# A change to a kernel

A Trainium2 kernel in raw Bass. Each change is traced through the code before it is run; then its result is given, and at the end why.

## The inputs

From the reference program:

~~~python
kernel_name = 'mk_vit_tower_postln_d1_tok_img256_r4_991035'
~~~

The reference program's inputs, by name, type and shape:

~~~text
x: float32 [16, 3, 128, 128]
L0_tok_conv_w: float32 [64, 3, 16, 16]
L0_tok_conv_b: float32 [64]
L0_tok_ln_w: float32 [64]
L0_tok_ln_b: float32 [64]
L0_tok_qkv_w: float32 [192, 64]
L0_tok_qkv_b: float32 [192]
L0_tok_proj_w: float32 [64, 64]
L0_tok_proj_b: float32 [64]
L0_tok_ff_w1: float32 [256, 64]
L0_tok_ff_b1: float32 [256]
L0_tok_ff_w2: float32 [64, 256]
L0_tok_ff_b2: float32 [64]
L0_attn_Wq: float32 [64, 64]
L0_attn_bq: float32 [64]
L0_attn_Wk: float32 [64, 64]
L0_attn_bk: float32 [64]
L0_attn_Wv: float32 [64, 64]
L0_attn_bv: float32 [64]
L0_attn_beta: float32 [2]
L0_ffn_ln1_w: float32 [64]
L0_ffn_ln2_w: float32 [64]
L0_ffn_wq: float32 [64, 64]
L0_ffn_wk: float32 [32, 64]
L0_ffn_wv: float32 [32, 64]
L0_ffn_wo: float32 [64, 64]
L0_ffn_router_w: float32 [8, 64]
L0_ffn_w1: float32 [8, 170, 64]
L0_ffn_w2: float32 [8, 64, 170]
L0_ffn_w3: float32 [8, 170, 64]
~~~

## The kernel

This version passes the check below. Parts that the changes do not touch are left out, as marked.

~~~python
import math
from contextlib import ExitStack
import concourse.bass as bass
from concourse import mybir
ALU = mybir.AluOpType
ACT = mybir.ActivationFunctionType
AX = mybir.AxisListType.X
F32 = mybir.dt.float32
F32R = mybir.dt.float32r
BF16 = mybir.dt.bfloat16
P = 128
B, C, IMG, PATCH = 16, 3, 128, 16
GRID = IMG // PATCH
N = GRID * GRID
D = 64
HALF = 64
COLS = B * N * D // P
HC = COLS // 2
KCH = C * PATCH * PATCH // P
W8 = B // 2
HEADS, HD = 8, 8
SLOTS = HEADS // 2
FF = 256
FH, FHD, FKV = 4, 16, 2
NE, HID = 8, 170
REST = HID - P
PER_REST = P // REST
RESTS = -(-NE // PER_REST)
CH = RESTS + NE
UPBUF = 3
def experts_of(chunk):
    if chunk < RESTS:
        return range(chunk * PER_REST, min((chunk + 1) * PER_REST, NE))
    return range(chunk - RESTS, chunk - RESTS + 1)
DOWN_AT = [D * n for n in range(CH + 1)]
EPS = 1e-5
EPS_RMS = 1e-6
XW = 2 * COLS + D
PAIR = 4 * HC
PACK_A = dict(ident=P, conv_b=1, centring=P, pos=N, ln_w=1, ln_b=1, ln2=1)
PACK_B = dict(ff1=FF, ff1_b=2, ff2=2 * D, ff2_b=1, wq=P, wk=P, wv=P, proj=P, bq=2, bk=1, bv=1, bp=1,
              slot_mask=SLOTS, group_mask=2)
PACK_C = dict(aqk=P, av=P, centring=P, abq=1, abk=1, abv=D, beta=2, cosines=2 * N,
              fq=P, fq_turned=P, fk=P, fk_turned=P, fv=2 * FKV * FHD, fo=P, router=NE, rope_cos=N, rope_sin=N,
              causal=2 * N, fhead_mask=FH // 2, rank=NE, ln1=1, pick=2 * NE, pick_rest=2 * RESTS * PER_REST)
PACK_D = dict(up=2 * CH * P)
PACK_E = dict(down=DOWN_AT[CH])
def width(pack):
    return sum(pack.values())
def columns(pack, name):
    at = 0
    for key, n in pack.items():
        if key == name:
            return slice(at, at + n)
        at += n
    raise KeyError(name)
def build(nc, x0, x0_last, x1, pack_a, pack_b, pack_c, pack_d, pack_e, out):
    with ExitStack() as ctx:
        def sb(name, shape, dt=F32):
            return ctx.enter_context(nc.sbuf_tensor(name, shape, dt))
        made = {}
        def sem(name):
            if name not in made:
                made[name] = ctx.enter_context(nc.semaphore(name))
            return made[name]
        idle_bf = sb("idle_bf", [P, 512], BF16)
        PS = ctx.enter_context(nc.psum_tensor("PS", [P, 8, 512], F32))
        A = sb("pack_a_sb", [P, width(PACK_A)])
# ... lines 69 to 74 left out
        def a(name):
            return A[:, columns(PACK_A, name)]
        def b(name):
            return Bp[:, columns(PACK_B, name)]
        def c(name):
            return Cp[:, columns(PACK_C, name)]
# ... lines 81 to 122 left out
        on = s2[:, :].rearrange("q (w d) -> q w d", d=D)
# ... lines 124 to 166 left out
        CONSTS = (1.0, EPS, EPS_RMS, EPS_RMS * EPS, -1.0)
        def const(value):
            n = CONSTS.index(value)
            return consts[:, n:n + 1]
        values_and_centring = Cp[:, columns(PACK_C, "av").start:columns(PACK_C, "centring").stop]
        PAIR_BANKS = (2, 6)
        QK2_BANKS = (4, 5)
        def two_products(g, k):
            return PS[:, PAIR_BANKS[g]:PAIR_BANKS[g] + 2, 0:HC].rearrange("q s (u k d) -> q u s k d", u=2, k=2)[:, :, :, k]
        def by_block(t, g):
            return half(t, g).rearrange("q (u s d) -> q u s d", u=2, s=2)
        ident_r = sb("ident_r", [P, P], F32R)
        bias_parts = sb("bias_parts", [P, 2, N], F32R)
        def tiles(t):
            return t[:, :].rearrange("q (t d) -> q t d", d=D)
        def half(t, g):
            return t[:, g * HC:(g + 1) * HC]
        def vo_part(h2, p, g):
            return vo[HALF * h2:HALF * h2 + HALF, p, 4 * g:4 * g + 4, :, h2, 0:HD]
        def vo3_part(h2, p, g):
            return vo3[HALF * h2:HALF * h2 + HALF, p, 4 * g:4 * g + 4, :, h2, 0:FHD]
        SCORE_BANKS = (6, 2)
        TURNED_BANKS = ((1, 4), (3, 7))
        UP_BANKS = ((2, 6), (1, 3), (0, 5))
        DOWN_BANKS = (4, 3, 0, 5, 4, 3, 0, 5)
        REST_SPREAD_BANKS = (0, 5, 2, 6, 1, 3)
        LOGITS_BANK = 4
        ROUTED_BANK = 7
        SPREAD_BANKS = (7, 1, 7, 1, 2, 6, 1, 6)
        FINAL_BANKS = (2, 6)
        REST_BANKS = (4, 7)
        HIGH_AFTER = 3
        PARTS_AT = 6
        ROUTE_AT = 7
        ROUTE_TURN = 2 * CH - 1
        CENTRED_BANKS = (6, 7)
        TURNED_PAIR_BANKS = (2, 6)
        TURNED2_BANKS = (0, 1)
        QKV_AT = (((0, 0), (1, 0), (4, 0)), ((1, 0), (5, HC), (5, 0)))
# ... lines 206 to 227 left out
        def _(pe):
            mm, tp = nc.tensor.matmul, nc.tensor.transpose
            ident = a("ident")
            def stay_awake(n, bank, cols=512):
                for _ in range(n):
                    mm(PS[:, bank, 0:cols], idle_bf[:, 0:P], idle_bf[:, 0:cols], start=True, stop=True)
# ... lines 234 to 252 left out
            def centre_embedding(g):
                pe.wait_ge(sem(f"emb_ready{g}"), 1)
                for u in (2 * g, 2 * g + 1):
                    t = mm(PS[:, CENTRED_BANKS[g], (u % 2) * P:(u % 2 + 1) * P], emb[:, u * P:(u + 1) * P], a("centring"),
                           start=True, stop=True)
                t.then_inc(sem("emb_centred"), 1)
            def turn_embedding(g):
                pe.wait_ge(sem("ln0_normed"), g + 1)
                for u in (2 * g, 2 * g + 1):
                    t = tp(PS[:, 4 + g, (u % 2) * P:(u % 2 + 1) * P], normed[:, u * P:(u + 1) * P], ident)
                t.then_inc(sem("emb_turned"), 1)
            def ffn_up(name, src, u_banks, g):
                pe.wait_ge(sem(name + "_in"), g + 1)
                for m in range(2):
                    for s in range(2):
                        r = slice(HALF * s, HALF * s + HALF)
                        t = mm(PS[:, u_banks[g] + s, m * HC:(m + 1) * HC], b("ff1")[r, m * P:(m + 1) * P],
                               src[r, g * HC:(g + 1) * HC], start=True, stop=True)
                t.then_inc(sem(name + "_up"), 1)
            def ffn_down(name, g, bank):
                for m in range(2):
                    pe.wait_ge(sem(name + "_gelu"), 2 * g + m + 1)
                    for s in range(2):
                        r = slice(HALF * s, HALF * s + HALF)
                        t = mm(PS[r, bank, 0:HC], b("ff2")[:, m * D:(m + 1) * D],
                               hidden[:, m, s, g * HC:(g + 1) * HC], start=(m == 0), stop=(m == 1))
                t.then_inc(sem(name + "_down"), 1)
            def values(src, w, wide, bank, g):
                for u in (2 * g, 2 * g + 1):
                    at = (u % 2) * 2 * wide
                    t = mm(PS[:, bank, at:at + 2 * wide], src[:, u * P:(u + 1) * P], w, start=True, stop=True)
                return t
            def keys1(g):
                k_bank, k_at = QKV_AT[g][1]
                pe.wait_ge(sem("f1_ready"), g + 1)
                mm(PS[:, k_bank, k_at:k_at + HC], b("wk"), half(f1, g), start=True, stop=True).then_inc(sem("k1_mm"), 1)
            def queries1(g):
                q_bank, q_at = QKV_AT[g][0]
                mm(PS[:, q_bank, q_at:q_at + HC], b("wq"), half(f1, g), start=True, stop=True).then_inc(sem("q1_mm"), 1)
            def values1(g):
                values(f1, b("wv"), D, 4 + g, g).then_inc(sem("v1_mm"), 1)
            def scores1(w):
                if w % 4 == 0:
                    pe.wait_ge(sem("q1_act"), w // 4 + 1)
                    pe.wait_ge(sem("k1_act"), w // 4 + 1)
                    pe.wait_ge(sem("k1_dve"), 3 * (w // 4 + 1))
                if w >= 2:
                    pe.wait_ge(sem("att1_shifted"), w - 1)
                for s in range(2):
                    r = slice(HALF * s, HALF * s + HALF)
                    t = mm(PS[:, SCORE_BANKS[w % 2] + s, 0:HC], q_groups[r, w ^ s].rearrange("q h n -> q (h n)"),
                           k_slots[r, w ^ s].rearrange("q h n -> q (h n)"), start=True, stop=True)
                t.then_inc(sem("att1_scores"), 1)
            def turn1(w):
                pe.wait_ge(sem("att1_shifted"), w + 1)
                if w == 1:
                    pe.wait_ge(sem("q1_act"), 2)
                if w >= 2:
                    pe.wait_ge(sem("att1_probs"), w - 1)
                for ch in range(4):
                    t = tp(PS[:, w % 2, ch * P:(ch + 1) * P], shifted[:, w % 2, ch * P:(ch + 1) * P], ident)
                t.then_inc(sem("att1_turned"), 1)
            def mix1(w):
# ... lines 316 to 319 left out
                wide = 2 * (HD + 1)
                for ch in range(4):
                    for s in range(2):
                        of, to = w ^ s, HALF * ((w ^ s) % 2)
                        at = ((w % 4 // 2 * 2 + s) * 4 + ch) * wide
                        col = (2 * s + ch % 2) * P + (ch // 2) * HALF
                        t = mm(PS[to:to + HALF, 4 + w // 4, at:at + wide], probs[:, w % 2, col:col + HALF],
                               vo[:, of % 2, (w // 2) * 2 + s, ch].rearrange("q e d -> q (e d)"), start=True, stop=True)
                t.then_inc(sem("att1_mixed"), 1)
            def mixed_to_features(name, bank, g):
                pe.wait_ge(sem(name + "_divided"), g + 1)
                for k in range(2):
                    t = tp(PS[:, bank, k * P:(k + 1) * P], s2[:, (2 * g + k) * P:(2 * g + k + 1) * P], ident)
                t.then_inc(sem(name + "_back"), 1)
            def project1(g):
                pe.wait_ge(sem("att1_ready"), g + 1)
                mm(PS[:, 2 + g, 0:HC], b("proj"), half(attended, g),
                   start=True, stop=True).then_inc(sem("proj_mm"), 1)
# ... lines 338 to 383 left out
            def open_scores2(g):
                for n in range(2):
                    mm(PS[:, g, 0:HC].rearrange("q (w n) -> q w n", n=N), ident_r[:, :],
                       bias_parts[:, n].unsqueeze(1).to_broadcast([P, 4, N]), start=(n == 0), stop=(n == 1), skip_group_check=True)
# ... lines 388 to 396 left out
            def queries_keys2(g):
                pe.wait_ge(sem("h3_ready"), g + 1)
                for s in range(2):
                    r = slice(HALF * s, HALF * s + HALF)
                    t = mm(PS[:, QK2_BANKS[s], 0:HC], c("aqk")[r], h3[r, g * HC:(g + 1) * HC], start=True, stop=True)
                t.then_inc(sem("qk2_mm"), 1)
            def turn2(g):
                pe.wait_ge(sem("att2_shifted"), g + 1)
                for u in (2 * g, 2 * g + 1):
                    t = tp(PS[:, TURNED2_BANKS[g], (u % 2) * P:(u % 2 + 1) * P], s2_shift[:, u * P:(u + 1) * P], ident)
                t.then_inc(sem("att2_turned"), 1)
            def scores2(g):
                pe.wait_ge(sem("q2_act"), g + 1)
                pe.wait_ge(sem("k2_dve"), g + 1)
                for w in range(4 * g, 4 * g + 4):
                    for s in range(2):
                        r = slice(HALF * s, HALF * s + HALF)
                        t = mm(PS[r, g, (w % 4) * N:(w % 4 + 1) * N], q2[r, w * N:(w + 1) * N],
                               k2[r, w * N:(w + 1) * N], start=False, stop=True, skip_group_check=True)
                t.then_inc(sem("att2_scores"), 1)
            def values2(g):
                for u in (2 * g, 2 * g + 1):
                    for s in range(2):
                        r = slice(HALF * s, HALF * s + HALF)
                        t = mm(PS[:, PAIR_BANKS[g] + s, (u % 2) * P:(u % 2 + 1) * P].rearrange("q (k d) -> q k d", k=2), h3[r, u * P:(u + 1) * P],
                               values_and_centring[r].rearrange("q (k s d) -> q k s d", k=2, s=2)[:, :, s],
                               start=True, stop=True)
                t.then_inc(sem("v2_mm"), 1)
            def mix2(g):
                pe.wait_ge(sem("v2_ready"), g + 1)
                pe.wait_ge(sem("att2_probs"), g + 1)
                for u in (2 * g, 2 * g + 1):
                    for s in range(2):
                        for p in range(2):
                            r = slice(HALF * p, HALF * p + HALF)
                            at = HC + (u % 2) * (D + 1)
                            t = mm(PS[r, PAIR_BANKS[g] + s, at:at + D + 1], p2[r, u, s * HALF:(s + 1) * HALF],
                                   v2[r, 2 * u + s, :], start=True, stop=True)
                t.then_inc(sem("att2_mixed"), 1)
            def open_scores3(i):
                mm(PS[:, 4 * (i // 2) + i % 2, :], ident_bf[:, :], causal_bf[:, :], start=True, stop=True, skip_group_check=True)
# ... lines 438 to 452 left out
            open_scores3(1)
            open_scores3(2)
            stay_awake(2, 5)
            open_scores3(3)
            def turn_h4(g):
                pe.wait_ge(sem("h4n_ready"), g + 1)
                for u in (2 * g, 2 * g + 1):
                    t = tp(PS[:, 3 + 4 * g, (u % 2) * P:(u % 2 + 1) * P], h4n[:, u * P:(u + 1) * P], ident)
                t.then_inc(sem("h4_turned"), 1)
            def values3(g):
                values(h4f, c("fv"), FKV * FHD, 3 + 4 * g, g).then_inc(sem("v3_mm"), 1)
            def turned_pair(g, pair):
                pe.wait_ge(sem("h4f_ready"), g + 1)
                for n, name in enumerate(pair):
                    t = mm(PS[:, TURNED_PAIR_BANKS[pair[0] == "fq"], n * HC:(n + 1) * HC], c(name), half(h4f, g), start=True, stop=True)
                t.then_inc(sem("qk3_mm"), 1)
            turn_h4(0)
            turned_pair(0, ("fk", "fk_turned"))
            turn_h4(1)
            turned_pair(0, ("fq", "fq_turned"))
            pe.wait_ge(sem("rope_k"), 1)
            turned_pair(1, ("fk", "fk_turned"))
            pe.wait_ge(sem("rope_q"), 1)
            turned_pair(1, ("fq", "fq_turned"))
            def scores3(g):
                pe.wait_ge(sem("q3_ready"), g + 1)
                pe.wait_ge(sem("k3_ready"), g + 1)
                for w in range(4 * g, 4 * g + 4):
                    for hg in range(2):
                        for s in range(2):
                            rows = slice(HALF * s + 32 * hg, HALF * s + 32 * hg + 32)
                            t = mm(PS[HALF * s:HALF * s + HALF, 4 * g + hg, (w % 4) * P:(w % 4 + 1) * P],
                                   q3[rows, w * N:(w + 1) * N], k3_heads[rows, w].rearrange("q h n -> q (h n)"),
                                   start=False, stop=True, skip_group_check=True)
                t.then_inc(sem("att3_scores"), 2)
            def turn3(i):
                if i >= 2:
                    pe.wait_ge(sem("att3_probs"), i - 1)
                pe.wait_ge(sem("att3_shifted"), i + 1)
                for n in range(4):
                    t = tp(PS[:, 2 + 4 * (i % 2), n * P:(n + 1) * P], shifted[:, i % 2, n * P:(n + 1) * P], ident)
                t.then_inc(sem("att3_turned"), 1)
            def mix3(i):
                g, ch = i // 2, i % 2
                if ch == 0:
                    pe.wait_ge(sem("v3_ready"), g + 1)
                pe.wait_ge(sem("att3_probs"), i + 1)
                wide = 2 * (FHD + 1)
                for k in range(2):
                    for s in range(2):
                        for p in range(2):
                            of, w = 2 * k + p, 4 * g + 2 * k + p
                            at = ((2 * k + s) * FKV + ch) * wide
                            t = mm(PS[HALF * p:HALF * p + HALF, 3 + 4 * g, at:at + wide],
                                   probs[:, i % 2, of * P + s * HALF:of * P + (s + 1) * HALF],
                                   vo3[:, p, (w // 2) * 2 + s, ch].rearrange("q e d -> q (e d)"), start=True, stop=True)
                t.then_inc(sem("att3_mixed"), 1)
            def open3(g):
                pe.wait_ge(sem("h4_split"), 2 * (g + 1))
                for n in range(2):
                    mm(PS[:, 4 * g, 0:HC], ident_r[:, :], xf[:, g, n], start=(n == 0), stop=(n == 1), skip_group_check=True)
            def output3(g):
                pe.wait_ge(sem("att3_ready"), g + 1)
                for u in (2 * g, 2 * g + 1):
                    t = mm(PS[:, 4 * g, (u % 2) * P:(u % 2 + 1) * P], attended3[:, u * P:(u + 1) * P], c("fo"),
                           start=False, stop=True, skip_group_check=True)
                t.then_inc(sem("fo_mm"), 1)
            def parts_to_features(g):
                pe.wait_ge(sem("parts_ready"), g + 1)
                for s in range(2):
                    for u in (2 * g, 2 * g + 1):
                        t = tp(PS[:, TURNED_BANKS[s][g], (u % 2) * P:(u % 2 + 1) * P], parts[:, 2 * u + s].rearrange("q l d -> q (l d)"), ident)
                t.then_inc(sem("parts_turned"), 1)
            scores3(0)
            values3(0)
            values3(1)
            scores3(1)
            turn3(0)
            turn3(1)
            mix3(0)
            mix3(1)
            turn3(2)
            mixed_to_features("att3", 3, 0)
            open3(0)
            output3(0)
            turn3(3)
            mix3(2)
            open3(1)
            mix3(3)
            stay_awake(2, 1)
            parts_to_features(0)
            mixed_to_features("att3", 7, 1)
            def router_products():
                pe.wait_ge(sem("router_made"), 3)
                for t8 in range(8):
                    u, s = t8 // 2, t8 % 2
                    t = mm(PS[:, LOGITS_BANK, t8 * 2 * NE:(t8 + 1) * 2 * NE], xf[:, u // 2, s, (u % 2) * P:(u % 2 + 1) * P],
                           router_parts[:, :, :].rearrange("q l e -> q (l e)"), start=True, stop=True)
                t.then_inc(sem("logits_mm"), 1)
            def routes_to_rows():
                pe.wait_ge(sem("route_split"), 1)
                for u in range(4):
                    t = tp(PS[:, ROUTED_BANK, u * P:(u + 1) * P], route_parts[:, u].rearrange("q c l k -> q (c l k)"), ident)
                t.then_inc(sem("routes_turned"), 1)
            def half_ready(g):
                pe.wait_ge(sem("xf_ready0"), g + 1)
                pe.wait_ge(sem("xf_ready1"), g + 1)
            pe.wait_ge(sem("up_split"), 2)
            half_ready(0)
            for n in range(2 * CH):
                g, ch = n // CH, n % CH
                if n == 1:
                    output3(1)
# ... lines 566 to 578 left out
                for v in range(2):
                    at = (2 * ch + v) * P
                    up = PS[:, UP_BANKS[n % UPBUF][v], :]
                    mm(up, up_hi[:, at:at + P], moving, start=True, stop=False)
                    mm(up, up_lo[:, at:at + P], moving, start=False, stop=True).then_inc(sem("up_mm"), 1)
            def expert_down(e, bank, tok):
                pe.wait_ge(sem("hh_ready"), CH + RESTS + e + 1)
                ch = RESTS + e
                for s in range(2):
                    t = mm(PS[HALF * s:HALF * s + HALF, bank, tok], down_w[:, DOWN_AT[ch]:DOWN_AT[ch] + D], hh[:, ch, s, tok],
                           start=True, stop=True)
                t.then_inc(sem("down_mm"), 1)
            def rests_down(g):
                tok = slice(g * HC, (g + 1) * HC)
                for ch in range(RESTS):
                    for s in range(2):
                        t = mm(PS[HALF * s:HALF * s + HALF, REST_BANKS[g], tok], down_w[:, DOWN_AT[ch]:DOWN_AT[ch] + D], hh[:, ch, s, tok],
                               start=(ch == 0), stop=(ch == RESTS - 1))
                t.then_inc(sem("rest_mm"), 1)
            def spread_routes(e, group):
                rows = slice(4 * NE * group, 4 * NE * (group + 1))
                mm(PS[:, SPREAD_BANKS[e], :], pick[rows, e, :], route_rows[rows, :], start=True, stop=True)\
                    .then_inc(sem("routes_spread"), 1)
            def spread_rests(t, group):
                rows = slice(4 * NE * group, 4 * NE * (group + 1))
                mm(PS[0:PER_REST * REST, REST_SPREAD_BANKS[t], :], pick_rest[rows, t, :], route_rows[rows, :], start=True, stop=True)\
                    .then_inc(sem("rests_spread"), 1)
            def turn_total(g):
                pe.wait_ge(sem("total_ready"), g + 1)
                for u in (2 * g, 2 * g + 1):
                    t = tp(PS[:, FINAL_BANKS[g], (u % 2) * P:(u % 2 + 1) * P], total[:, u * P:(u + 1) * P], ident)
                t.then_inc(sem("total_turned"), 1)
# ... lines 611 to 654 left out
        def _(act):
            f = nc.scalar.activation
            def bring_table(func):
                f(table_use[:, :], const(1.0), func)
            def roots(name, dst, factor, eps):
                for g in range(2):
                    act.wait_ge(sem(name + "_sq_sum"), g + 1)
                    f(dst[:, 4 * g:4 * g + 4], sq_sums[:, 4 * g:4 * g + 4], ACT.Sqrt, scale=factor, bias=const(eps))\
                        .then_inc(sem(name + "_std"), 1)
            def gelus(name, u_banks, g, between=None):
                act.wait_ge(sem(name + "_up"), g + 1)
                for m in range(2):
                    if m == 1 and between:
                        between()
                    f(hidden[:, m, :, g * HC:(g + 1) * HC],
                      PS[:, u_banks[g]:u_banks[g] + 2, m * HC:(m + 1) * HC],
                      ACT.Gelu_apprx_tanh, bias=b("ff1_b")[:, m:m + 1]).then_inc(sem(name + "_gelu"), 1)
            act.wait_ge(sem("set_up"), 2)
            bring_table(ACT.Sqrt)
            def squares0(g):
                act.wait_ge(sem("emb_centred"), g + 1)
                f(half(squares, g), PS[:, CENTRED_BANKS[g], 0:HC], ACT.Square).then_inc(sem("ln0_squared"), 1)
# ... lines 677 to 687 left out
            def queries1(g):
                act.wait_ge(sem("q1_mm"), g + 1)
                for h in range(2):
                    t = f(q_groups[:, 4 * g:4 * g + 4, h, :], PS[:, QKV_AT[g][0][0], 0:HC].rearrange("q (w n) -> q w n", n=N), ACT.Identity,
                          scale=b("group_mask")[:, h:h + 1], bias=b("bq")[:, h:h + 1])
                t.then_inc(sem("q1_act"), 1)
            def last_slot1(g):
                act.wait_ge(sem("kf_ready"), g + 1)
                f(k_slots[:, 4 * g:4 * g + 4, SLOTS - 1, :], half(kf, g).rearrange("q (w n) -> q w n", n=N), ACT.Copy,
                  scale=b("slot_mask")[:, SLOTS - 1:SLOTS]).then_inc(sem("k1_act"), 1)
            def values1(g):
                act.wait_ge(sem("v1_mm"), g + 1)
                src = PS[HALF:P, 4 + g, 0:HC].rearrange("q (t c e d) -> q t c e d", t=4, c=4, e=2)
                for h2_ in range(2):
                    t = f(vo_part(h2_, 1, g), src[:, :, :, h2_, :], ACT.Copy)
                t.then_inc(sem("v1_act"), 1)
# ... lines 704 to 710 left out
            def attended_copy1(g):
                act.wait_ge(sem("att1_back"), g + 1)
                f(half(attended, g), PS[:, g, 0:HC], ACT.Copy).then_inc(sem("att1_ready"), 1)
# ... lines 714 to 733 left out
            for g in range(2):
                act.wait_ge(sem("qk2_mm"), g + 1)
                for s in range(2):
                    r = slice(HALF * s, HALF * s + HALF)
                    t = f(q2[r, g * HC:(g + 1) * HC], PS[r, QK2_BANKS[s], 0:HC], ACT.Identity, scale=float(D) ** -0.5, bias=q2_bias[r, :])
                t.then_inc(sem("q2_act"), 1)
# ... lines 740 to 746 left out
            for g in range(2):
                if g == 1:
                    act.wait_ge(sem("ln1_in"), 2)
                    f(half(squares, 1), half(sum2, 1), ACT.Square).then_inc(sem("ln1_squared"), 1)
                at = slice(4 * g, 4 * g + 4)
                act.wait_ge(sem("ln1_sq_sum"), g + 1)
                f(std_rms[:, at], sq_sums[:, at], ACT.Sqrt, scale=(1.0 + EPS_RMS) / D, bias=const(EPS_RMS * EPS))\
                    .then_inc(sem("rms1_std"), 1)
            for g in range(2):
                act.wait_ge(sem("h4_turned"), g + 1)
                f(half(h4f, g), PS[:, 3 + 4 * g, 0:HC], ACT.Copy, scale=c("ln1")).then_inc(sem("h4f_ready"), 1)
            for g in range(2):
# ... lines 759 to 762 left out
                t.then_inc(sem("k3_ready"), 1)
                if g == 0:
                    bring_table(ACT.Exp)
            scale3 = float(FHD) ** -0.5
            def values3(g):
                act.wait_ge(sem("v3_mm"), g + 1)
                for h2_ in range(2):
                    for p in range(2):
                        src = PS[HALF * p:HALF * (p + 1), 3 + 4 * g, 0:P].rearrange(
                            "q (t c d) -> q t c d", t=4, c=FKV)
                        t = f(vo3_part(h2_, p, g), src, ACT.Copy)
                t.then_inc(sem("v3_ready"), 1)
            def probabilities3(i):
                act.wait_ge(sem("att3_turned"), i + 1)
                if i >= 2:
                    act.wait_ge(sem("att3_mixed"), i - 1)
                f(probs[:, i % 2, :], PS[:, 2 + 4 * (i % 2), :], ACT.Exp, scale=scale3).then_inc(sem("att3_probs"), 1)
            def attended_copy3(g):
                act.wait_ge(sem("att3_back"), g + 1)
                f(half(attended3, g), PS[:, 3 + 4 * g, 0:HC], ACT.Copy).then_inc(sem("att3_ready"), 1)
            def squares3(g):
                act.wait_ge(sem("fo_mm"), g + 1)
                f(squares_eps[:, 4 * g:4 * g + 4, 0:D], PS[:, 4 * g, 0:HC].rearrange("q (t d) -> q t d", d=D), ACT.Square,
                  scale=float(D) ** -0.5).then_inc(sem("rms2_squared"), 1)
            def high_part(g):
                act.wait_ge(sem("rms2_normed"), g + 1)
                f(parts[:, 4 * g:4 * g + 4, 0, :].bitcast(F32R), tiles(h5n)[:, 4 * g:4 * g + 4], ACT.Copy)\
                    .then_inc(sem("high_ready"), 1)
            def turned_copy(g):
                act.wait_ge(sem("parts_turned"), g + 1)
                f(xf[:, g, 1, :], PS[:, TURNED_BANKS[1][g], 0:HC], ACT.Copy).then_inc(sem("xf_ready1"), 1)
            act.wait_ge(sem("vo_set"), 6)
            values3(0)
            probabilities3(0)
            probabilities3(1)
            values3(1)
            probabilities3(2)
            attended_copy3(0)
            squares3(0)
            probabilities3(3)
            bring_table(ACT.Silu)
            turned_copy(0)
            attended_copy3(1)
            for n in range(2 * CH):
                act.wait_ge(sem("up_mm"), 2 * n + 1)
                if n >= UPBUF:
                    act.wait_ge(sem("hh_ready"), n - UPBUF + 1)
                f(gate[:, n % UPBUF, :], PS[:, UP_BANKS[n % UPBUF][0], :], ACT.Silu).then_inc(sem("gated"), 1)
                if n == 0:
                    squares3(1)
                if n == HIGH_AFTER:
                    high_part(1)
                if n == PARTS_AT - 1:
                    turned_copy(1)
                if n == ROUTE_AT + 2:
                    act.wait_ge(sem("logits_read"), 1)
                    f(small["silu_plus"][:, :, :], small["shift"][:, :, :], ACT.Silu, scale=-1.0, bias=const(1.0))\
                        .then_inc(sem("router_silu"), 1)
                if n == ROUTE_AT + 3:
                    f(small["silu_minus"][:, :, :], small["shift"][:, :, :], ACT.Silu, bias=const(-1.0))\
                        .then_inc(sem("router_silu"), 1)
                if n == ROUTE_TURN - 1:
                    act.wait_ge(sem("routes_turned"), 1)
                    f(route_rows[:, :], PS[:, ROUTED_BANK, :], ACT.Copy).then_inc(sem("route_rows_made"), 1)
            for t in (4, 5):
                used = REST * len(experts_of(t // 2))
# ... lines 829 to 847 left out
        def _(pool):
# ... lines 849 to 857 left out
            for h2_ in range(2):
                pool.wait_ge(sem("vo_set"), h2_ + 1)
                g_.memset(vo[HALF * h2_:HALF * h2_ + HALF, :, :, :, h2_, HD:HD + 1], 1.0).then_inc(sem("vo_set"), 1)
            pool.wait_ge(sem("vo_set"), 3)
            g_.memset(vo3[:, :, :, :, :, :], 0.0).then_inc(sem("vo_set"), 1)
            for h2_ in range(2):
                pool.wait_ge(sem("vo_set"), h2_ + 4)
                g_.memset(vo3[HALF * h2_:HALF * h2_ + HALF, :, :, :, h2_, FHD:FHD + 1], 1.0).then_inc(sem("vo_set"), 1)
            pool.wait_ge(sem("vo_set"), 6)
            pool.wait_ge(sem("ln0_sq_sum"), 2)
# ... lines 868 to 922 left out
            for g in range(2):
                at = slice(4 * g, 4 * g + 4)
                pool.wait_ge(sem("rms2_sq_sum"), g + 1)
                g_.tensor_tensor(rstd_rms[:, at], sq_sums[:, at], minus_half[:, at], ALU.pow).then_inc(sem("rms2_rstd"), 1)
            def pair(dst, x0, x1, op):
                return g_.tensor_tensor(small[dst][:, :, :], small[x0][:, :, :], x1, op)
            def spread(name):
                return few[name][:, :].unsqueeze(2).to_broadcast([P, 8, NE])
            routed, helped = sem("router_step"), sem("router_help")
            pool.wait_ge(routed, 1)
            pair("shift", "logits", spread("top"), ALU.subtract).then_inc(sem("logits_read"), 1)
            pool.wait_ge(routed, 3)
            pair("below1", "rank1", spread("first_rank"), ALU.subtract).then_inc(helped, 1)
# ... lines 936 to 957 left out
            def sum_pair(dst, other):
                g_.tensor_tensor(product[:, dst], product[:, dst], product[:, other], ALU.add).then_inc(sem("pairs_summed"), 1)
# ... lines 960 to 968 left out
        def _(ve):
            v = nc.vector
            def block_sums(name, w, n):
                v.reduce_sum(means[:, 0:n], w.rearrange("q (n d) -> q n d", d=D), AX).then_inc(sem("block_sums"), 1)
            def less_means(name, w, n):
                blocks = w.rearrange("q (n d) -> q n d", d=D)
                ve.wait_ge(sem("block_sums"), 1 + ("av", "abv").index(name))
                return v.scalar_tensor_tensor(out=blocks, in0=means[:, 0:n].unsqueeze(2).to_broadcast([P, n, D]),
                                              scalar=-1.0 / D, in1=blocks, op0=ALU.mult, op1=ALU.add)
            def centre(name, w, n):
                block_sums(name, w, n)
                return less_means(name, w, n)
            def sum_squares(name, g):
                ve.wait_ge(sem(name + "_squared"), g + 1)
                v.reduce_sum(sq_sums[:, 4 * g:4 * g + 4], tiles(squares)[:, 4 * g:4 * g + 4], AX)\
                    .then_inc(sem(name + "_sq_sum"), 1)
            def invert(name, g, dst, src):
                ts = slice(4 * g, 4 * g + 4)
                ve.wait_ge(sem(name + "_std"), g + 1)
                v.reciprocal(dst[:, ts], src[:, ts]).then_inc(sem(name + "_rstd"), 1)
            def scale(name, g, dst, src, by):
                ts = slice(4 * g, 4 * g + 4)
                ve.wait_ge(sem(name + "_rstd"), g + 1)
                return v.tensor_tensor(tiles(dst)[:, ts], tiles(src)[:, ts], by[:, ts].unsqueeze(2).to_broadcast([P, 4, D]),
                                       ALU.mult)
            def normalised0(g):
                ts = slice(4 * g, 4 * g + 4)
                ve.wait_ge(sem("ln0_rstd"), g + 1)
                v.tensor_tensor(tiles(normed)[:, ts], PS[:, CENTRED_BANKS[g], 0:HC].rearrange("q (t d) -> q t d", d=D),
                                rstd[:, ts].unsqueeze(2).to_broadcast([P, 4, D]), ALU.mult).then_inc(sem("ln0_normed"), 1)
            def place0(g):
                ve.wait_ge(sem("emb_turned"), g + 1)
                v.scalar_tensor_tensor(out=half(h0, g).rearrange("q (w n) -> q w n", n=N),
                                       in0=PS[:, 4 + g, 0:HC].rearrange("q (w n) -> q w n", n=N), scalar=a("ln_w"),
                                       in1=pos_b[:, :].unsqueeze(1).to_broadcast([P, W8 // 2, N]),
                                       op0=ALU.mult, op1=ALU.add).then_inc(sem("ffn1_in"), 1)
            def centre_values2():
                centre("av", c("av"), 2).then_inc(sem("v2_centred"), 1)
                ve.wait_ge(sem("v2_centred"), 1)
                centre("abv", c("abv"), 1).then_inc(sem("v2_centred"), 1)
            def keys1(g):
                ve.wait_ge(sem("k1_mm"), g + 1)
                bank, at = QKV_AT[g][1]
                if g == 1:
                    ve.wait_ge(sem("v1_mm"), 2)
                v.tensor_scalar(half(kf, g), PS[:, bank, at:at + HC], b("bk"), None, ALU.add).then_inc(sem("kf_ready"), 1)
            def first_slots1(g, slots):
                ve.wait_ge(sem("kf_ready"), g + 1)
                for h in slots:
                    t = v.tensor_scalar(k_slots[:, 4 * g:4 * g + 4, h, :], half(kf, g).rearrange("q (w n) -> q w n", n=N),
                                        b("slot_mask")[:, h:h + 1], None, ALU.mult)
                t.then_inc(sem("k1_dve"), len(slots))
            def values1(g):
                ve.wait_ge(sem("v1_mm"), g + 1)
                src = PS[0:HALF, 4 + g, 0:HC].rearrange("q (t c e d) -> q t c e d", t=4, c=4, e=2)
                for h2_ in range(2):
                    t = v.tensor_copy(vo_part(h2_, 0, g), src[:, :, :, h2_, :])
                t.then_inc(sem("v1_dve"), 1)
            def shift(name, rows, n):
                ve.wait_ge(sem(name + "_scores"), n + 1)
                if n >= 2:
                    ve.wait_ge(sem(name + "_turned"), n - 1)
                tops = top[:, n % 2, :].rearrange("q (b h) -> q b h", b=2)
                v.reduce_max(tops, rows, AX).then_inc(sem(name + "_top"), 1)
                ve.wait_ge(sem(name + "_top"), n + 1)
                v.tensor_tensor(shifted[:, n % 2, :].rearrange("q (b h n) -> q b h n", b=2, n=N), rows,
                                tops.unsqueeze(3).to_broadcast([P, 2, 4, N]), ALU.subtract)\
                    .then_inc(sem(name + "_shifted"), 1)
            def divide(name, bank, g, heads, size):
                ve.wait_ge(sem(name + "_mixed"), (4 if name == "att1" else 2) * (g + 1))
                mix = PS[:, bank, 0:4 * heads * (size + 1)].rearrange("q (w h d) -> q w h d", w=4, h=heads)
                rec = r1[:, 4 * g:4 * g + 4, 0:heads]
                v.reciprocal(rec, mix[:, :, :, size]).then_inc(sem(name + "_recip"), 1)
                ve.wait_ge(sem(name + "_recip"), g + 1)
                v.tensor_tensor(on[:, 4 * g:4 * g + 4, :].rearrange("q w (h d) -> q w h d", h=heads), mix[:, :, :, 0:size],
                                rec.unsqueeze(3).to_broadcast([P, 4, heads, size]), ALU.mult)\
                    .then_inc(sem(name + "_divided"), 1)
# ... lines 1046 to 1062 left out
            for w in range(W8):
                bank = SCORE_BANKS[w % 2]
                shift("att1", PS[:, bank:bank + 2, 0:HC].rearrange("q b (h n) -> q b h n", n=N), w)
                if w == 0:
                    ve.wait_ge(sem("vo_set"), 3)
# ... lines 1068 to 1073 left out
                if w == 6:
                    divide("att1", 4, 0, HEADS, HD)
            ve.wait_ge(sem("up_w_loaded"), 16)
            v.tensor_scalar(up_hi[:, :], up_w[:, :], a("ln2"), None, ALU.mult).then_inc(sem("up_high"), 1)
            divide("att1", 5, 1, HEADS, HD)
            ve.wait_ge(sem("biases_made"), 2)
            ve.wait_ge(sem("up_high"), 1)
            def residual1(g):
                ve.wait_ge(sem("proj_mm"), g + 1)
                v.scalar_tensor_tensor(out=half(h2, g), in0=PS[:, 2 + g, 0:HC], scalar=proj_bias[:, 0:1],
                                       in1=half(h0, g), op0=ALU.add, op1=ALU.add).then_inc(sem("ffn2_in"), 1)
            def up_low(g):
                up = slice(g * CH * P, (g + 1) * CH * P)
                v.scalar_tensor_tensor(out=up_lo[:, up], in0=up_w[:, up], scalar=a("ln2"), in1=up_hi[:, up].bitcast(F32),
                                       op0=ALU.mult, op1=ALU.subtract).then_inc(sem("up_split"), 1)
            def ffn2_out(g):
                ve.wait_ge(sem("ffn2_down"), g + 1)
                v.scalar_tensor_tensor(out=half(h3, g), in0=PS[:, 6 + g, 0:HC], scalar=b("ff2_b"),
                                       in1=half(h2, g), op0=ALU.add, op1=ALU.add).then_inc(sem("h3_ready"), 1)
            def keys2(g):
                ve.wait_ge(sem("qk2_mm"), g + 1)
                for s in range(2):
                    r, other = slice(HALF * s, HALF * s + HALF), slice(HALF - HALF * s, P - HALF * s)
                    t = v.tensor_scalar(k2[r, g * HC:(g + 1) * HC], PS[other, QK2_BANKS[s], 0:HC], c("abk")[other], None, ALU.add)
                t.then_inc(sem("k2_dve"), 1)
# ... lines 1099 to 1105 left out
            def shift2(g):
                ts = slice(4 * g, 4 * g + 4)
                rows = PS[:, g, 0:HC].rearrange("q (w n) -> q w n", n=N)
                ve.wait_ge(sem("att2_scores"), g + 1)
                v.reduce_max(s2_top[:, ts], rows, AX).then_inc(sem("att2_top"), 1)
                ve.wait_ge(sem("att2_top"), g + 1)
                v.tensor_tensor(tiles(s2_shift)[:, ts], rows, s2_top[:, ts].unsqueeze(2).to_broadcast([P, 4, N]),
                                ALU.subtract).then_inc(sem("att2_shifted"), 1)
            def values2(g):
                ve.wait_ge(sem("v2_mm"), g + 1)
                v.tensor_tensor(v2[:, 4 * g:4 * g + 4, 0:D].rearrange("q (u s) d -> q u s d", s=2), two_products(g, 0),
                                c("abv").unsqueeze(1).unsqueeze(1).to_broadcast([P, 2, 2, D]), ALU.add).then_inc(sem("v2_ready"), 1)
# ... lines 1118 to 1123 left out
            def divide2(g):
                ts = slice(4 * g, 4 * g + 4)
                mixed2 = PS[:, PAIR_BANKS[g]:PAIR_BANKS[g] + 2, HC:HC + 2 * (D + 1)].rearrange("q s (u d) -> q u s d", d=D + 1)
                r = r2[:, ts].rearrange("q (u s) -> q u s", s=2)
                ve.wait_ge(sem("att2_mixed"), g + 1)
                v.reciprocal(r, mixed2[:, :, :, D]).then_inc(sem("att2_recip"), 1)
                ve.wait_ge(sem("att2_recip"), g + 1)
                v.tensor_tensor(by_block(o2, g), mixed2[:, :, :, 0:D], r.unsqueeze(3).to_broadcast([P, 2, 2, D]),
                                ALU.mult).then_inc(sem("o2_ready"), 1)
            def residual2(g):
                ve.wait_ge(sem("o2_ready"), g + 1)
                v.tensor_tensor(by_block(sum2, g), two_products(g, 1), by_block(o2, g), ALU.add).then_inc(sem("ln1_in"), 1)
            def normalised1(g):
                invert("rms1", g, rstd_rms, std_rms)
                scale("rms1", g, h4n, sum2, rstd_rms).then_inc(sem("h4n_ready"), 1)
            divide2(0)
            values2(1)
            residual2(0)
            ve.wait_ge(sem("ln1_in"), 1)
            v.tensor_tensor(half(squares, 0), half(sum2, 0), half(sum2, 0), ALU.mult).then_inc(sem("ln1_squared"), 1)
            sum_squares("ln1", 0)
            divide2(1)
            residual2(1)
            normalised1(0)
            sum_squares("ln1", 1)
            normalised1(1)
            cos_sin = Cp[:, columns(PACK_C, "rope_cos").start:columns(PACK_C, "rope_sin").stop].rearrange(
                "q (k n) -> q k n", k=2).unsqueeze(2).to_broadcast([P, 2, 4, N])
            def rotate(g, pair):
                ve.wait_ge(sem("qk3_mm"), 2 * g + pair + 1)
                return v.tensor_tensor(rope[:, 2 * pair:2 * pair + 2, g * HC:(g + 1) * HC].rearrange("q k (w n) -> q k w n", n=N),
                                       PS[:, TURNED_PAIR_BANKS[pair], :].rearrange("q (k w n) -> q k w n", k=2, n=N),
                                       cos_sin, ALU.mult)
            for g in range(2):
                rotate(g, 0).then_inc(sem("rope_k"), 1)
                ve.wait_ge(sem("rope_k"), g + 1)
                v.tensor_tensor(half(kr, g), half(rope[:, 0], g), half(rope[:, 1], g), ALU.add).then_inc(sem("kr_ready"), 1)
                rotate(g, 1).then_inc(sem("rope_q"), 1)
            def shift3(i):
                g, hg = i // 2, i % 2
                shift("att3", PS[:, 4 * g + hg, :].rearrange("q (b h n) -> q b h n", b=2, n=N), i)
            def normalised(g):
                ts = slice(4 * g, 4 * g + 4)
                ve.wait_ge(sem("rms2_rstd"), g + 1)
                v.tensor_tensor(tiles(h5n)[:, ts], PS[:, 4 * g, 0:HC].rearrange("q (t d) -> q t d", d=D),
                                rstd_rms[:, ts].unsqueeze(2).to_broadcast([P, 4, D]), ALU.mult).then_inc(sem("rms2_normed"), 1)
            def low_part(g):
                ts = slice(4 * g, 4 * g + 4)
                ve.wait_ge(sem("high_ready"), g + 1)
                v.tensor_tensor(parts[:, ts, 1, :], tiles(h5n)[:, ts], parts[:, ts, 0, :], ALU.subtract)\
                    .then_inc(sem("parts_ready"), 1)
            def turned_copy(g):
                ve.wait_ge(sem("parts_turned"), g + 1)
                v.tensor_copy(xf[:, g, 0, :], PS[:, TURNED_BANKS[0][g], 0:HC]).then_inc(sem("xf_ready0"), 1)
            def residual(g):
                v.tensor_tensor(half(h45, g), PS[:, 4 * g, 0:HC], half(h4, g), ALU.add).then_inc(sem("h45_ready"), 1)
            def sum_squares3(g):
                ve.wait_ge(sem("rms2_squared"), g + 1)
                v.reduce_sum(sq_sums[:, 4 * g:4 * g + 4], squares_eps[:, 4 * g:4 * g + 4], AX).then_inc(sem("rms2_sq_sum"), 1)
            def high_part(g):
                ts = slice(4 * g, 4 * g + 4)
                ve.wait_ge(sem("rms2_rstd"), g + 1)
                v.tensor_tensor(parts[:, ts, 0, :].bitcast(F32R), PS[:, 4 * g, 0:HC].rearrange("q (t d) -> q t d", d=D),
                                rstd_rms[:, ts].unsqueeze(2).to_broadcast([P, 4, D]), ALU.mult).then_inc(sem("high_ready"), 1)
            shift3(0)
            shift3(1)
            shift3(2)
            scale("ln1", 0, h4, sum2, rstd).then_inc(sem("h4_ready"), 1)
            scale("ln1", 1, h4, sum2, rstd).then_inc(sem("h4_ready"), 1)
            divide("att3", 3, 0, FH, FHD)
            shift3(3)
            sum_squares3(0)
            high_part(0)
            normalised(0)
            ve.wait_ge(sem("rms2_normed"), 1)
            low_part(0)
            divide("att3", 7, 1, FH, FHD)
            turned_copy(0)
            residual(0)
            def spread(name):
                return few[name][:, :].unsqueeze(2).to_broadcast([P, 8, NE])
            rank = c("rank").unsqueeze(1).to_broadcast([P, 8, NE])
            logit_parts = PS[:, LOGITS_BANK, 0:16 * NE].rearrange("q (t l e) -> q t e l", l=2, e=NE)
            routes = route_parts[:, :, 2, :]
            routed = sem("router_step")
            helped = sem("router_help")
            def top_of(dst, src):
                return v.reduce_max(few[dst][:, :], small[src][:, :, :], AX)
            def sum_of(dst, src):
                return v.reduce_sum(few[dst][:, :], small[src][:, :, :], AX)
            for n in range(2 * CH):
                g, ch = n // CH, n % CH
                ve.wait_ge(sem("gated"), n + 1)
                ve.wait_ge(sem("up_mm"), 2 * n + 2)
                v.tensor_tensor(hh[:, ch, :, g * HC:(g + 1) * HC], PS[:, UP_BANKS[n % UPBUF][1], :].rearrange("q (s c) -> q s c", s=2),
                                gate[:, n % UPBUF, :].rearrange("q (s c) -> q s c", s=2), ALU.mult).then_inc(sem("hh_ready"), 1)
                if n == 0:
# ... lines 1221 to 1226 left out
                if n == PARTS_AT - 2:
                    turned_copy(1)
                if n == ROUTE_AT:
                    ve.wait_ge(sem("logits_mm"), 1)
# ... lines 1231 to 1234 left out
                if n == ROUTE_AT + 2:
                    ve.wait_ge(sem("logits_read"), 1)
                    v.scalar_tensor_tensor(out=small["rank1"][:, :, :], in0=small["shift"][:, :, :], scalar=0.0, in1=rank,
                                           op0=ALU.is_equal, op1=ALU.mult).then_inc(routed, 1)
                if n == ROUTE_AT + 3:
# ... lines 1240 to 1280 left out
            def weight_rest(t):
                used = REST * len(experts_of(t // 2))
                ve.wait_ge(sem("rests_spread"), t + 3)
                v.tensor_tensor(hh[0:used, t // 2, t % 2, :], PS[0:used, REST_SPREAD_BANKS[t], :], hh[0:used, t // 2, t % 2, :], ALU.mult)\
                    .then_inc(sem("rest_weighted"), 1)
# ... lines 1286 to 1297 left out
            def total_of(g):
                ve.wait_ge(sem("experts_summed"), 2)
                ve.wait_ge(sem("pairs_summed"), 4)
                v.tensor_tensor(half(summed, g), half(summed, g), half(product[:, 4], g), ALU.add).then_inc(sem("experts_summed"), 1)
                ve.wait_ge(sem("experts_summed"), g + 3)
                ve.wait_ge(sem("rest_mm"), g + 1)
                v.tensor_tensor(half(total, g), half(PS[:, REST_BANKS[g], :], g), half(summed, g), ALU.add)\
                    .then_inc(sem("total_ready"), 1)
            def residual_of(g):
                ve.wait_ge(sem("total_turned"), g + 1)
                ve.wait_ge(sem("h45_step"), g + 3)
                v.tensor_tensor(half(h6, g), PS[:, FINAL_BANKS[g], 0:HC], half(h45, g), ALU.add).then_inc(sem("h6_ready"), 1)
# ... lines 1310 to 1321 left out
def layouts(np, t):
    def w(name):
        return np.asarray(t[name])
    def both(m):
        return np.concatenate([m, m], axis=0)
    def diag(m):
        n = m.shape[1]
        z = np.zeros((P, 2 * n), np.float32)
        z[:D, :n] = m
        z[D:, n:] = m
        return z
    def col(vec):
        return both(vec.reshape(D, 1))
    def row(vec):
        return np.broadcast_to(vec.reshape(1, -1), (P, vec.size))
    def pack(names, parts):
        assert {k: v.shape[1] for k, v in parts.items()} == names, \
            {k: v.shape for k, v in parts.items() if v.shape[1] != names.get(k)}
        return np.ascontiguousarray(np.concatenate([parts[k] for k in names], axis=1))
# ... lines 1341 to 1363 left out
    cosines = np.concatenate([np.cos(two_pi * dist / np.float32(period)) for period in (24.0, 720.0)], axis=1)
    inv_freq = 1.0 / 10000.0 ** (np.arange(0, FHD, 2, dtype=np.float32) / FHD)
    freqs = np.outer(n, inv_freq)
    emb = np.concatenate([freqs, freqs], axis=-1)
    cos, sin = np.cos(emb).T.astype(np.float32), np.sin(emb).T.astype(np.float32)
    sign = np.where(np.arange(FHD) < FHD // 2, -1.0, 1.0)[:, None].astype(np.float32)
    turned = (np.arange(FHD) + FHD // 2) % FHD
    wq = w("L0_ffn_wq").reshape(FH, FHD, D)
    wk = w("L0_ffn_wk").reshape(FKV, FHD, D)[[h // (FH // FKV) for h in range(FH)]]
    spread_row, rest_col = np.arange(P)[:, None], np.arange(2 * RESTS * PER_REST)[None, :]
    causal = np.where(n[:, None] >= n[None, :], 0.0, -1e30).astype(np.float32)
    pack_c = pack(PACK_C, dict(
# ... lines 1376 to 1383 left out
        rope_cos=both(np.tile(cos, (FH, 1))), rope_sin=both(np.tile(sign * sin, (FH, 1))),
        causal=both(np.tile(causal, (1, 2))),
        fhead_mask=(feature // FHD % (FH // 2) == np.arange(FH // 2)[None, :]).astype(np.float32),
        rank=row(np.arange(NE, 0, -1).astype(np.float32)), ln1=col(w("L0_ffn_ln1_w")),
        pick=((spread_row % NE == np.arange(2 * NE)[None, :] // 2) & (spread_row // NE % 2 == np.arange(2 * NE)[None, :] % 2)).astype(np.float32),
# ... lines 1389 to 1393 left out
    for ch in range(CH):
# ... lines 1395 to 1402 left out
    at = KCH // 2 - 1
    last = np.concatenate([x[0, at].reshape(P, 2, 2 * HC), weights[at].reshape(P, 2, D)], axis=2).transpose(1, 0, 2)
    return dict(x0=np.ascontiguousarray(np.concatenate([x[0, :at], weights[:at]], axis=2)), x0_last=np.ascontiguousarray(last), x1=np.ascontiguousarray(x[1]), pack_a=pack_a, pack_b=pack_b, pack_c=pack_c, pack_d=pack_d, pack_e=down)
def kernel(**inputs):
# ... lines 1407 to 1411 left out
    for name, arr in layouts(np, inputs).items():
        arrays[name + "_dram"] = arr
        args.append(nc.dram_tensor(name + "_dram", arr.shape, mybir.dt.from_np(arr.dtype), kind="ExternalInput").ap())
    args.append(nc.dram_tensor("out_dram", (B, N, D), F32, kind="ExternalOutput").ap())
# ... lines 1416 to 1419 left out
~~~

## The check

Each version is built for the chip and then run in the instruction-level simulator with its race detector on. The run must end, and the outputs must be finite and agree with the reference within bounds. A version can fail by a data race, a semaphore race, a deadlock, NaN or inf, wrong values, a read of memory that it has not written, or a refusal by the build. The simulator fills memory that was never written with NaN and refuses most reads of bytes that still belong to an earlier tile.

## Change 1, to the kernel above

~~~diff
--- before.py
+++ after.py
@@ -474,17 +474,21 @@
             turned_pair(1, ("fk", "fk_turned"))
             pe.wait_ge(sem("rope_q"), 1)
             turned_pair(1, ("fq", "fq_turned"))
-            def scores3(g):
+            def scores3(i):
+                g, k = i // 2, i % 2
+                if g == 1:
+                    pe.wait_ge(sem("att3_shifted"), k + 1)
                 pe.wait_ge(sem("q3_ready"), g + 1)
                 pe.wait_ge(sem("k3_ready"), g + 1)
-                for w in range(4 * g, 4 * g + 4):
+                for w in (4 * g + 2 * k, 4 * g + 2 * k + 1):
                     for hg in range(2):
                         for s in range(2):
                             rows = slice(HALF * s + 32 * hg, HALF * s + 32 * hg + 32)
-                            t = mm(PS[HALF * s:HALF * s + HALF, 4 * g + hg, (w % 4) * P:(w % 4 + 1) * P],
+                            at = g * HC + (w % 2) * P
+                            t = mm(PS[HALF * s:HALF * s + HALF, 4 * k + hg, at:at + P],
                                    q3[rows, w * N:(w + 1) * N], k3_heads[rows, w].rearrange("q h n -> q (h n)"),
                                    start=False, stop=True, skip_group_check=True)
-                t.then_inc(sem("att3_scores"), 2)
+                t.then_inc(sem("att3_scores"), 1)
             def turn3(i):
                 if i >= 2:
                     pe.wait_ge(sem("att3_probs"), i - 1)
@@ -493,15 +497,15 @@
                     t = tp(PS[:, 2 + 4 * (i % 2), n * P:(n + 1) * P], shifted[:, i % 2, n * P:(n + 1) * P], ident)
                 t.then_inc(sem("att3_turned"), 1)
             def mix3(i):
-                g, ch = i // 2, i % 2
-                if ch == 0:
+                g, k = i // 2, i % 2
+                if k == 0:
                     pe.wait_ge(sem("v3_ready"), g + 1)
                 pe.wait_ge(sem("att3_probs"), i + 1)
                 wide = 2 * (FHD + 1)
-                for k in range(2):
+                for ch in range(2):
                     for s in range(2):
                         for p in range(2):
-                            of, w = 2 * k + p, 4 * g + 2 * k + p
+                            of, w = 2 * ch + p, 4 * g + 2 * k + p
                             at = ((2 * k + s) * FKV + ch) * wide
                             t = mm(PS[HALF * p:HALF * p + HALF, 3 + 4 * g, at:at + wide],
                                    probs[:, i % 2, of * P + s * HALF:of * P + (s + 1) * HALF],
@@ -524,11 +528,13 @@
                         t = tp(PS[:, TURNED_BANKS[s][g], (u % 2) * P:(u % 2 + 1) * P], parts[:, 2 * u + s].rearrange("q l d -> q (l d)"), ident)
                 t.then_inc(sem("parts_turned"), 1)
             scores3(0)
+            scores3(1)
             values3(0)
+            turn3(0)
+            scores3(2)
             values3(1)
-            scores3(1)
-            turn3(0)
             turn3(1)
+            scores3(3)
             mix3(0)
             mix3(1)
             turn3(2)
@@ -800,8 +806,8 @@
             attended_copy3(0)
             squares3(0)
             probabilities3(3)
+            turned_copy(0)
             bring_table(ACT.Silu)
-            turned_copy(0)
             attended_copy3(1)
             for n in range(2 * CH):
                 act.wait_ge(sem("up_mm"), 2 * n + 1)
@@ -1160,8 +1166,8 @@
                 v.tensor_tensor(half(kr, g), half(rope[:, 0], g), half(rope[:, 1], g), ALU.add).then_inc(sem("kr_ready"), 1)
                 rotate(g, 1).then_inc(sem("rope_q"), 1)
             def shift3(i):
-                g, hg = i // 2, i % 2
-                shift("att3", PS[:, 4 * g + hg, :].rearrange("q (b h n) -> q b h n", b=2, n=N), i)
+                g, k = i // 2, i % 2
+                shift("att3", PS[:, 4 * k:4 * k + 2, g * HC:(g + 1) * HC].rearrange("q b (h n) -> q b h n", n=N), i)
             def normalised(g):
                 ts = slice(4 * g, 4 * g + 4)
                 ve.wait_ge(sem("rms2_rstd"), g + 1)
@@ -1189,8 +1195,8 @@
             shift3(1)
             shift3(2)
             scale("ln1", 0, h4, sum2, rstd).then_inc(sem("h4_ready"), 1)
+            divide("att3", 3, 0, FH, FHD)
             scale("ln1", 1, h4, sum2, rstd).then_inc(sem("h4_ready"), 1)
-            divide("att3", 3, 0, FH, FHD)
             shift3(3)
             sum_squares3(0)
             high_part(0)
~~~

### Trace

1. Hunks in diff order.
   - `scores3`: the argument becomes i, with g, k = i//2, i%2. Output banks become 4k+hg, columns g*HC + (w%2)*P. `att3_scores` rises by 1 per call, and a wait on `att3_shifted` is added for g = 1.
   - `mix3`: k comes from i and ch becomes the loop. `of` = 2*ch+p; output bank 3+4g.
   - PE order: scores3(0), scores3(1), values3(0), turn3(0), scores3(2), values3(1), turn3(1), scores3(3), mix3(0), mix3(1), turn3(2).
   - ACT: `turned_copy(0)` moves ahead of `bring_table(ACT.Silu)`.
   - `shift3`: reads banks 4k and 4k+1, columns g*HC to (g+1)*HC.
   - DVE: `divide("att3", 3, 0, ...)` moves ahead of `scale("ln1", 1, ...)`.

2. Sizes. COLS = 16*64*64/128 = 512, HC = 256, N = 64, P = 128. scores3(0): windows 0,1 to banks 0,1, columns 0:256. scores3(1): windows 2,3 to banks 4,5, columns 0:256. scores3(2): windows 4,5 to banks 0,1, columns 256:512. scores3(3): windows 6,7 to banks 4,5, columns 256:512. Every (window, hg, s) is written once, each piece 128 columns wide, and the last ends at 512. No overlap and no gap.

3. Do the new places hold the causal bias and set written bits? `open_scores3(i)` writes `PS[:, 4 * (i // 2) + i % 2, :]`, banks 0,1,4,5, whole bank, with start=True. The score matmuls use start=False and add. The Trainium skill, PSUM page, says a later `first_mm` clears the whole bank's bits on the quadrants it writes. PE work between the opens and scores3(3) uses banks 2 and 6 (turned pairs, turn3), 3 and 7 (turn_h4, values3). mix3 follows. Nothing restarts banks 0,1,4,5 in between, so the bits survive. The bias is the same for each window, as one `causal_bf` serves all four banks and the old code placed four windows in each.

4. Bank collisions between scores and the DVE reads? scores3(2) writes banks 0,1, which shift3(0) read. `pe.wait_ge(sem("att3_shifted"), k + 1)` gives 1, reached when shift3(0)'s subtract completes. Its reduce_max completed before, through `att3_top`. scores3(3) writes banks 4,5 and waits for 2, after shift3(1). scores3(1) runs beside shift3(0), but on banks 4,5 against 0,1. Closed by the added wait.

5. Row tiles. Rows 0:32 and 64:96 go to bank 4k, rows 32:64 and 96:128 to bank 4k+1. The two writers of one bank use partitions 0:64 and 64:128, so different quadrants. The rule about two row tiles in one bank × quadrant is not touched.

6. Semaphore count. `att3_scores` is i+1 after scores3(i). `shift` waits for n+1, giving 1,2,3,4 over the four calls. All increments come from PE matmuls, which complete in program order. The old total was also 2*2 = 4.

7. The read in shift3. i=0: PS[:, 0:2, 0:256] as [P,2,4,64]. i=2: PS[:, 0:2, 256:512]. i=3: PS[:, 4:6, 256:512]. tops is [P,2,4] and the subtract output is [P,2,4,64], so shapes agree. It is the form the att1 shift gives, two banks with 256 columns each. One PSUM tensor input plus an SBUF one is legal on DVE.

8. Does mix3 find its window? In `shifted`, block = 2*hg + w%2. turn3 transposes block n in place. mix3 uses `of` = 2*ch+p with w = 4g+2k+p, whose w%2 is p. For i=3, ch=1, p=0: of = 2, bank 5, window 6, which is block 2*1+0. The value operand takes (w//2)*2+s = 2*3+s, and ch selects the KV head equal to hg. For i=0, ch=0, p=1: of = 1, window 1, correct. The output offset ((2k+s)*2+ch)*34 is unchanged as a set, last end 7*34+34 = 272.

9. divide reads 272 columns of bank 3 after `att3_mixed` 2, when both k halves are written. For g=1 it waits for 4, after mix3(2) and mix3(3). Both halves are complete before each read.

10. turn3(0) now precedes the waits `q3_ready` 2 and `k3_ready` 2. Could it overwrite bank 2 while rotate(1, 0) still reads? On DVE, `ve.wait_ge(sem("rope_k"), g + 1)` at g=1 demands completion of that rotate before shift3(0) runs, and turn3(0) waits for `att3_shifted` 1. Bank 2 is closed. Bank 6 is read by rotate(1, 1), which DVE does not wait on. turn3(1) follows scores3(2), whose `q3_ready` wait for 2 needs the second query rotation, and it also waits for shift3(1), later on the strictly FIFO DVE. Bank 6 is closed as well.

11. Reuse of `shifted` and `probs`. shift3(2) waits for `att3_turned` 1, shift3(3) for 2. probabilities3(2) waits for `att3_mixed` 1, probabilities3(3) for 2. turn3(2) waits for `att3_probs` 1 before bank 2 is rewritten, turn3(3) for 2. Each slot i%2 is still released by index i-2.

12. Later writers of the moved banks. open3(0) writes bank 0 with start=True, and new shift3(2) reads bank 0 columns 256:512. turn3(2), before open3(0) on PE, waits for `att3_shifted` 3. open3(1) writes bank 4; shift3(3) reads banks 4,5, and turn3(3) waits for 4 first. `stay_awake(2, 1)` and parts_to_features(0) write bank 1 after mix3(3), later still. ACT's squares3(0) reads bank 0 only after `fo_mm` 1. No reader is left.

13. Deadlock walk. PE: scores3(0), scores3(1), values3(0); DVE shift3(0); PE turn3(0), scores3(2), values3(1). DVE shift3(1) needs `att3_scores` 2, already there. PE turn3(1), scores3(3). ACT values3(0) has `v3_mm` 1, probabilities 0 and 1 follow turns 0 and 1, values3(1) has `v3_mm` 2. mix3(0) and mix3(1) go on; shift3(2) has `att3_scores` 3 and `att3_turned` 1; turn3(2) goes on. No wait points forward in a cycle.

14. The divide now stands before the second h4 scale. It needs mix3(1), which needs `att3_probs` 2 and `v3_ready` 1, not `h4_ready`. The second scale follows unconditionally, and open3(0), waiting for `h4_split` 2, stands after mix3(1). Even a splitter needing both halves would be served. `h4_ready` still counts half 0 then half 1. The splitter's lines are left out.

15. values3 moves. Banks 3 and 7 were read by ACT into `h4f`; turned_pair waited for `h4f_ready` 1 and 2 before either product. mix3(0) writes bank 3 after `v3_ready` 1, mix3(2) writes bank 7 after 2. The ACT reads are thus finished.

16. `turned_copy(0)` before the Silu table. It needs `parts_turned` 1, from low_part(0) through squares3(0), earlier on ACT. PE reaches parts_to_features(0) after mix3(3), fed by probabilities3(3), also earlier. Copy is in every table set by the skill's ScalarE page, and xf[:, 0, 1] was last read by open3(0), before parts_to_features on PE. No cycle and no early overwrite.

17. Weighing. The riskiest new access is scores3(2) adding into banks 0 and 1 beside the half that DVE reads. The wait on `att3_shifted` closes it, and turn3(2)'s wait for 3 closes the later overwrite by open3(0). The window mapping agrees on every index tried. The forecast is that the version passes, with the small remainder in the left-out producers of q3, k3_heads and the h4 split.

Verdict before the run: it passes the check (chance of passing: 93 in 100).

### Result

The version passed the check. It also gave the right result on a Trainium2 chip.

## Why change 1 passed

A near version failed with a data race:

~~~text
PsumBankConflict: PSUM bank conflict (core 0): PE WRITE(PS) and the earlier PE WRITE(PS) both use PSUM bank 0, partitions 0-31, and nothing orders them: the earlier instruction is PE instruction #274 and engine PE is only synchronized with PE instructions through #269. PSUM collision: two Tensor Engine matmuls from different row tiles (stationary operands at SBUF partitions 0 and 32, tiling mode 32x64) write the same PSUM bank quadrant (partitions 0-63 and 0-63) without ordering. The PE array runs different row tiles of one tiling mode concurrently; on trn2 this is NRT error 1004 (PSUM_COLLISION) at 4 or more fp32 columns per matmul and silently wrong sums at 1-2 columns.
[cut]
~~~

From that version to this one:

~~~diff
--- before.py
+++ after.py
@@ -477,4 +477,6 @@
             def scores3(i):
                 g, k = i // 2, i % 2
+                if g == 1:
+                    pe.wait_ge(sem("att3_shifted"), k + 1)
                 pe.wait_ge(sem("q3_ready"), g + 1)
                 pe.wait_ge(sem("k3_ready"), g + 1)
@@ -483,6 +485,6 @@
                         for s in range(2):
                             rows = slice(HALF * s + 32 * hg, HALF * s + 32 * hg + 32)
-                            at = hg * HC + (w % 2) * P
-                            t = mm(PS[HALF * s:HALF * s + HALF, 4 * g + k, at:at + P],
+                            at = g * HC + (w % 2) * P
+                            t = mm(PS[HALF * s:HALF * s + HALF, 4 * k + hg, at:at + P],
                                    q3[rows, w * N:(w + 1) * N], k3_heads[rows, w].rearrange("q h n -> q (h n)"),
                                    start=False, stop=True, skip_group_check=True)
@@ -529,9 +531,9 @@
             scores3(1)
             values3(0)
+            turn3(0)
             scores3(2)
-            turn3(0)
+            values3(1)
+            turn3(1)
             scores3(3)
-            turn3(1)
-            values3(1)
             mix3(0)
             mix3(1)
@@ -1166,5 +1168,5 @@
             def shift3(i):
                 g, k = i // 2, i % 2
-                shift("att3", PS[:, 4 * g + k, :].rearrange("q (b h n) -> q b h n", b=2, n=N), i)
+                shift("att3", PS[:, 4 * k:4 * k + 2, g * HC:(g + 1) * HC].rearrange("q b (h n) -> q b h n", n=N), i)
             def normalised(g):
                 ts = slice(4 * g, 4 * g + 4)
~~~

The riskiest spot is the output of `scores3`. For one window the operands start at partition 32*hg (plus 64 for s = 1), so hg 0 and hg 1 are different row tiles, and both write partitions 0:64 (or 64:128).

`PS[HALF * s:HALF * s + HALF, 4 * k + hg, at:at + P]` gives each hg its own bank: 0 and 1, or 4 and 5. The two row tiles that do share a bank, s = 0 and s = 1, write separate quadrants.

The near version used bank `4 * g + k` and put hg in the column, `hg * HC`. Rows 0:32 and 32:64 then both wrote bank 0, partitions 0-63, at different columns. The message names exactly that: stationary operands at partitions 0 and 32, bank 0. Disjoint columns do not help. The PSUM page and the message state this rule alike.

The passing layout reuses banks 0, 1, 4 and 5 for g = 1 while DVE reads the g = 0 columns. That is why `pe.wait_ge(sem("att3_shifted"), k + 1)` stands there, and why `shift3` reads `PS[:, 4 * k:4 * k + 2, g * HC:(g + 1) * HC]`. The same layout without that wait was not run. The kernel before the change also had hg in the bank, `4 * g + hg`.

The trace in hindsight. Step 5 decided it: it separates row groups by bank and the s pair by quadrant, and step 4 closes the collision of PE writes with DVE reads. Steps 10 and 14 lean on left-out producers of `q3_ready` and on the h4 splitter. Step 3 relies on an `open_scores3(0)` whose call is left out. The pass settles these for the simulator. The chip run gave the right result, which agrees with it.

To carry over. When small-K matmuls are regrouped over PSUM banks, list each one's row tile, tiling mode, bank and output quadrant: two row tiles of one tiling mode must not share a bank and quadrant unordered, even at disjoint columns. If the regrouping makes a later group share a bank still being read, look for a wait on that reader.
